# A change to a kernel

A Trainium2 kernel in raw Bass. Each change is traced through the code before it is run; then its result is given, and at the end why.

## The inputs

From the reference program:

~~~python
kernel_name = 'mk_conv_preact_d4_conv_nhwc96_04ac01'
~~~

The reference program's inputs, by name, type and shape:

~~~text
x: float32 [8, 64, 64, 96]
L0_conv_in_proj_w: float32 [384, 96]
L0_conv_conv_w: float32 [192, 1, 3, 3]
L0_conv_conv_b: float32 [192]
L0_conv_x_proj_w: float32 [152, 192]
L0_conv_dt_projs_w: float32 [768, 6]
L0_conv_A_logs: float32 [768, 16]
L0_conv_Ds: float32 [768]
L0_conv_dt_projs_bias: float32 [768]
L0_conv_norm_w: float32 [192]
L0_conv_norm_b: float32 [192]
L0_conv_out_proj_w: float32 [96, 192]
L1_conv_in_proj_w: float32 [384, 96]
L1_conv_conv_w: float32 [192, 1, 3, 3]
L1_conv_conv_b: float32 [192]
L1_conv_x_proj_weight: float32 [4, 38, 192]
L1_conv_dt_projs_weight: float32 [4, 192, 6]
L1_conv_dt_projs_bias: float32 [4, 192]
L1_conv_A_logs: float32 [768, 16]
L1_conv_Ds: float32 [768]
L1_conv_direction_Bs: float32 [4, 16]
L1_conv_pf_w1: float32 [32, 2]
L1_conv_pf_b1: float32 [32]
L1_conv_pf_w2: float32 [4, 32]
L1_conv_pf_b2: float32 [4]
L1_conv_ln_g: float32 [192]
L1_conv_ln_b: float32 [192]
L1_conv_out_proj_w: float32 [96, 192]
L2_conv_in_proj_w: float32 [384, 96]
L2_conv_conv_w: float32 [192, 1, 3, 3]
L2_conv_conv_b: float32 [192]
L2_conv_x_proj_weight: float32 [4, 38, 192]
L2_conv_dt_projs_weight: float32 [4, 192, 6]
L2_conv_dt_projs_bias: float32 [4, 192]
L2_conv_A_logs: float32 [768, 16]
L2_conv_Ds: float32 [768]
L2_conv_ln_gamma: float32 [192]
L2_conv_ln_beta: float32 [192]
L2_conv_out_proj_w: float32 [96, 192]
L3_conv_in_proj_w: float32 [384, 96]
L3_conv_conv_w: float32 [192, 1, 3, 3]
L3_conv_conv_b: float32 [192]
L3_conv_x_proj_weight: float32 [4, 38, 192]
L3_conv_dt_projs_weight: float32 [4, 192, 6]
L3_conv_dt_projs_bias: float32 [4, 192]
L3_conv_A_logs: float32 [768, 16]
L3_conv_Ds: float32 [768]
L3_conv_ln_gamma: float32 [192]
L3_conv_ln_beta: float32 [192]
L3_conv_out_proj_w: float32 [96, 192]
~~~

## The kernel

This version passes the check below. Parts that the changes do not touch are left out, as marked.

~~~python
from contextlib import ExitStack
import numpy as np
import concourse.bass as bass
from concourse import mybir
ALU = mybir.AluOpType
ACT = mybir.ActivationFunctionType
AX_X = mybir.AxisListType.X
F32 = mybir.dt.float32
F32R = mybir.dt.float32r
U32 = mybir.dt.uint32
P = 128
HH = WW = 64
L = HH * WW
DM = 96
DI = 192
DB = DI - P
K = 4
N = 16
R = 6
XD = R + 2 * N
G8 = P // N
UN = DI // G8
UA = P // G8
CH = 1024
NC = L // CH
SL = 512
NS = L // SL
BLK = L // P
RDA = 4
RH = 8
LEAD = 5
Z_AT = (6, 16)
ACT_STEPS = {6: [("soft", 0, 0)], 8: [("split", 2)], 9: [("soft", 0, 1)], 10: [("soft", 0, 2)], 11: [("soft", 0, 3)],
             12: [("soft", 0, 4)], 16: [("soft", 1, 0)], 17: [("soft", 1, 1)], 18: [("soft", 1, 2), ("split", 0)],
             19: [("soft", 1, 3)], 20: [("split", 1)], 21: [("soft", 1, 4)]}
REST_AT, DU_B_AT, OUT_A_AT = (10, 21), 6, 22
POOL_STEPS = {7: [("split", 2)], 10: [("soft", 0, 0)], 12: [("soft", 0, 1)], 14: [("soft", 0, 2)], 15: [("split", 0)],
              18: [("split", 1)], 22: [("soft", 1, 0)], 25: [("soft", 1, 1)]}
CREDIT = 32
PADW = WW + 2
LAYERS = [
# ... lines 42 to 46 left out
def unit_place(t):
    if t < UA:
        return True, t % 4, t // 4
    return False, (t - UA) % 2, (t - UA) // 2
def by_columns(ap):
    return ap.rearrange("p (h w) -> p w h", w=WW)
def span(i, n):
    return slice(i * n, (i + 1) * n) if isinstance(i, int) else bass.ds(i * n, n)
def by_order(spec):
    d = spec["dirs"]
    return list(range(K)) if d[0] == "g" else [d.index(kind) for kind in ("n", "rn", "w", "rw")]
def build(nc, B, layers, t_in, out):
    ctx = ExitStack()
    with ctx:
        def sb(name, shape, dt=F32):
            return ctx.enter_context(nc.sbuf_tensor(name, shape, dt))
        def sem(name):
            return ctx.enter_context(nc.semaphore(name))
        def dram(name, shape):
            return nc.dram_tensor(name, shape, F32, kind="Internal").ap()
# ... lines 67 to 73 left out
        w_in = sb("w_in", [DM, 2 * DI])
# ... lines 75 to 83 left out
        V_D, V_DTB, V_CB, V_G, V_B, V_DS = 0, 4, 8, 9, 10, 13
# ... lines 85 to 98 left out
        SHARED = 36 * CH
        with nc.sbuf_tensor("split_parts", [P, 12 * CH], F32R) as parts:
            pass
        arena = sb("arena", [P, SHARED])
        at = [0]
        def place(n, start=None):
            if start is not None:
                at[0] = start
            a = arena[:, at[0]:at[0] + n]
            at[0] += n
            return a
# ... lines 110 to 126 left out
        xdt = [place(L), place(L)]
        x_in = place(L)
        xn = place(PADW * PADW)
        xn_img = xn[0:DM, :].rearrange("p (h w) -> p h w", w=PADW)
        xdr = [place(L, 6 * L), place(L)]
        tok_x = place(BLK * DI, 2 * L)
        tok_g = [place(BLK * DI, 0)]
        permA, permB = zip(*[(place(L), place(L)) for _ in range(2)])
        xdt_tab = [place(L), place(L)]
        tok_g.append(place(BLK * DI))
        x_all = place(L, 7 * L)
        xg = place(L, 0)
        gates = place(L, 6 * L), place(L, 8 * L)
        sq = [place(2 * SL, 3 * L), place(2 * SL)]
        rs = [place(SL) for _ in range(3)]
        xout = [place(SL) for _ in range(2)]
        yin = [(place(L, 0), place(L)), (place(L), place(L))]
        tok_o = [place(BLK * DI), place(BLK * DI)]
        ytok = [place(BLK * DI, 0)] + [place(BLK * DI) for _ in range(K - 1)]
        xg_tab = place(L)
        gates_tab = place(L, 0), place(L)
        spread = place(4 * 4 * P, 0)
        cw_rows = place(9 * DI, 2048)
        coords = place(K * L, 4096)
        hid = [place(SL), place(SL)]
        logit = [place(4 * P) for _ in range(3)]
        red = [place(P) for _ in range(3)]
        ps = ctx.enter_context(nc.psum_tensor("banks", [P, 8, 512], F32))
        def bank(i, rows=P, cols=512, row0=0):
            return ps[row0:row0 + rows, i, 0:cols]
        ps_dt = ps[:, 0:2, :].rearrange("p a b -> p (a b)")
        ps_du = [ps[:, 2 + 2 * i:4 + 2 * i, :].rearrange("p a b -> p (a b)") for i in range(2)]
        ps_y = ps[:, 6:8, :].rearrange("p a b -> p (a b)")
        class Count:
            def __init__(self, c, m, k):
                self.c, self.m, self.k = (c, m, k) if not isinstance(c, int) else (None, 0, c * m + k)
            def __add__(self, n):
                return Count(self.c, self.m, self.k + n) if self.c is not None else Count(0, 0, self.k + n)
            def __sub__(self, n):
                return self + -n
            def __mul__(self, n):
                return Count(self.c, self.m * n, self.k * n) if self.c is not None else Count(0, 0, self.k * n)
        class Signal:
            def __init__(self, name, per, credit=CREDIT):
                self.h, self.per, self.credit = sem(name), per, credit
            def at(self, gb, n):
                b, g0 = gb
                n = n if isinstance(n, Count) else Count(0, 0, n)
                v = g0 * self.per + n.k + self.credit
                assert v >= 0
                if n.c is not None:
                    v = n.c * n.m + v
                return v if isinstance(b, int) else b * self.per + v
        CHK = K * NC
        CONV_ENDS = [4 * (i // 3) + (1, 2, 4)[i % 3] for i in range(3 * NS // 2)]
        const_in = sem("const_in")
        const_ok = sem("const_ok")
        wts_in = sem("wts_in")
        wts_ok = sem("wts_ok")
        init_dve = sem("init_dve")
        setup_dve = sem("setup_dve")
        setup_exp = sem("setup_exp")
# ... lines 189 to 191 left out
        x_ld = Signal("x_loaded", 16, 0)
# ... lines 193 to 209 left out
        dt_f = Signal("dt_spread", CHK * UN)
        du_f = Signal("du_spread", CHK * UN)
        ex = Signal("decay_ready", CHK * UN)
        dbu = Signal("dbu_ready", CHK * UN)
        sc = Signal("scanned", CHK * UN)
        ca = Signal("carry_kept", CHK * UN)
        pr = Signal("times_c", CHK * UN)
        yq = Signal("y_summed", CHK * 6)
        ev = Signal("y_out", CHK * 2)
        stA = Signal("yA_stored", CHK * 16, 0)
        stB = Signal("yB_stored", CHK * 16, 0)
        z_pe = Signal("z_ready", CHK * 2)
        z_act = Signal("z_taken", CHK * 2)
        sp_a = Signal("softplus_abs", CHK * 2)
        sp_e = Signal("softplus_exp", CHK * 2)
        sp_w = Signal("softplus_one_plus", CHK * 2)
        sp_l = Signal("softplus_log", CHK * 2)
        sp_r = Signal("softplus_rest", CHK * 2)
        sp_s = Signal("softplus_partial", CHK * 2)
        dt_ok = Signal("dt_ready", CHK * 2)
# ... lines 230 to 235 left out
        zz_pe = Signal("gate_summed", 3 * NS // 2)
        zz_act = Signal("gate_ready", 2 * NS)
        mu_pe = Signal("mean_ready", NS)
        yc = Signal("y_centred", NS)
        sq_act = Signal("squares_ready", NS)
        va_pe = Signal("variance_ready", NS)
        ln_act = Signal("log_variance", NS)
        rs_act = Signal("rstd_ready", NS)
        yn = Signal("y_normed", NS)
        af = Signal("y_affine", NS)
        gt = Signal("y_gated", NS)
        op_pe = Signal("out_projected", NS)
        xo = Signal("x_out", NS)
        xo_st = [Signal(f"x_stored{i}", NS // 2 * 16, 0) for i in range(2)]
        tk_pe = Signal("tokens_turned", BLK // 2)
        tk_cp = Signal("tokens_copied", BLK // 2)
        tk_st = Signal("tokens_stored", 4 * 16, 0)
        tg = [Signal(f"tokens_gathered{i}", K // 2 * BLK * 16, 0) for i in range(2)]
        pm_cpA = Signal("gatheredA_copied", K * NS)
        pm_cpB = Signal("gatheredB_copied", K * NS)
        ga_pe = Signal("gatheredA_turned", K * NS)
        gb_pe = Signal("gatheredB_turned", K * NS)
        yt_ld = [Signal(f"scan_y_loaded{i}", 2 * 32, 0) for i in range(2)]
# ... lines 259 to 270 left out
        def reverse(kind):
            return "r" in kind
        def stored(kind):
            return int("w" in kind)
        def place_of(c, kind):
            return c * -1 + (NC - 1) if reverse(kind) else c
        def x_tiles(tab, k):
            return (xs_one, xs_two)[k % 2 if tab else 0]
        def ln_eps(li, rows=P):
            return vecA[0:rows, 11:12] if layers[li]["eps"] == 1e-6 else vecA[0:rows, 12:13]
        def per_layer():
            for i, spec in enumerate(layers):
                yield i, spec, i * B, spec["dirs"][0] == "g"
        def loaded(eng, li, b, c, k):
            s, one = (ld_mix, (2 + 2 * K) * 16) if mixed[li] else (ld_all, 64)
            alike = sum(q == mixed[li] for q in mixed[:li])
            eng.wait_ge(s[k % 2].h, s[k % 2].at((b, alike * B), Count(c, 2 * one, (k // 2 + 1) * one)))
        def nxt(c, k):
            return (c, k + 1) if k < K - 1 else (c + 1, 0)
        def chunks(eng, body):
            with eng.Fori(0, NC - 1) as c:
                for k in range(K):
                    body(c, k, False)
            for k in range(K):
                body(NC - 1, k, k == K - 1)
        def uno(c, k, t):
            return Count(c, K * UN, k * UN + t)
        def cno(c, k):
            return Count(c, K, k)
        def passed(eng):
            eng.sem_inc(step_done[eng], 1)
        def credit(eng, *signals):
            for s in signals:
                eng.sem_inc(s.h, CREDIT)
        @block.sync
        def _(sp):
            sp.wait_ge(init_dve, 1)
            for dst, src in ((ident[:], t_in["c_ident"]), (spread, t_in["c_spread"]), (gather8[:], t_in["c_gather8"]),
                             (mean192[:], t_in["c_mean192"]), (mean3[:], t_in["c_mean3"]), (order[:], t_in["c_order"])):
                sp.dma_start(dst, src).then_inc(const_in, 16)
            for li, spec, g0, tab in per_layer():
                src_x = t_in["x"] if li == 0 else stream[li - 1]
                dst_x = out if li == len(layers) - 1 else stream[li]
                nm = spec["name"] + "_"
                if li:
                    for i in range(2):
                        sp.wait_ge(xo_st[i].h, xo_st[i].at((0, g0), 0))
                loads = [(w_in[:], t_in[nm + "in_proj_w"]),
                         (cw_rows[0:DM, :], t_in[nm + "conv_w"].unsqueeze(0).broadcast_to([DM, 9 * DI])),
                         (w_dt[0:R, :], t_in[nm + spec["dtw"]]), (a_neg[:], t_in[nm + "A_logs"]),
# ... lines 321 to 325 left out
                for j, k in enumerate(by_order(spec)):
                    for dst, rows in ((w_xpA, slice(0, P)), (w_xpB, slice(P, DI))):
                        loads.append((dst[:, j * XD:(j + 1) * XD], t_in[nm + spec["xproj"]][rows, k * XD:(k + 1) * XD]))
                if tab:
                    loads += [(dir_b[R:R + N, :], t_in[nm + "direction_Bs"]),
                              (coords[0:2, :], t_in["c_coords"]),
                              (pf[0:2, 0:32], t_in[nm + "pf_w1"]), (pf[0:32, 32:33], t_in[nm + "pf_b1"]),
                              (pf[0:32, 36:40], t_in[nm + "pf_w2"]),
                              (pf[:, 40:44], t_in[nm + "pf_b2"].unsqueeze(0).broadcast_to([P, K]))]
                for dst, src in loads:
                    sp.dma_start(dst, src).then_inc(wts_in, 16)
                sp.wait_ge(wts_ok, ready[li])
                with sp.Fori(0, B) as b:
                    gb, tb, nb = (b, g0), (b, 0), (b, g0 - B * sum(is_tab[:li]))
                    ld = ld_mix if mixed[li] else ld_all
                    def load(c, k):
                        par = k % 2
                        sp.wait_ge(z_pe.h, z_pe.at(gb, cno(c, k) * 2))
                        passed(sp)
                        kind = spec["dirs"][k]
                        cols = span(place_of(c, kind), CH)
                        sp.dma_start(rank[0:R, :], xd_d[k, 0:R, cols]).then_inc(ld_r.h, 16)
                        sp.wait_ge(ev.h, ev.at(gb, (cno(c, k) - 1) * 2))
                        passed(sp)
                        sp.wait_ge(pr.h, pr.at(gb, (cno(c, k) - 1) * UN))
                        passed(sp)
                        sp.wait_ge(du_ok.h, du_ok.at(gb, cno(c, k) * 2))
                        passed(sp)
                        src, (xA, xB) = k if tab else stored(kind), x_tiles(tab, k)
                        sp.dma_start(xA, xs_d[src, 0:P, cols]).then_inc(ld[par].h, 16)
                        sp.dma_start(xB[0:DB, :], xs_d[src, P:DI, cols]).then_inc(ld[par].h, 16)
                        for dst, row in ((bt[par], R), (ct[par], R + N)):
                            if mixed[li]:
                                for m in range(K):
                                    alike = reverse(spec["dirs"][m]) == reverse(kind)
                                    src = (xd_d if alike else xr_d)[m, row:row + N, cols].unsqueeze(1).broadcast_to([N, G8 // K, CH])
                                    sp.dma_start(dst[m:P:K, :], src).then_inc(ld[par].h, 16)
                            else:
                                src = xd_d[k, row:row + N, cols].unsqueeze(1).broadcast_to([N, G8, CH])
                                sp.dma_start(dst, src).then_inc(ld[par].h, 16)
                    sp.dma_start(x_in[0:DM, :], src_x[b]).then_inc(x_ld.h, 16)
                    if tab:
                        for q in range(4):
                            blocks = slice(q * BLK // 4, (q + 1) * BLK // 4)
                            sp.wait_ge(tk_cp.h, tk_cp.at(tb, (q + 1) * BLK // 8))
                            sp.dma_start(xtok_d.rearrange("(n p) d -> p n d", p=P)[:, blocks, :],
                                         tok_x.rearrange("p (n d) -> p n d", d=DI)[:, blocks, :]).then_inc(tk_st.h, 16)
                        for k in range(K):
                            sp.wait_ge(pm_dve.h, pm_dve.at(gb, k + 1))
                            sp.wait_ge(pm_act.h, pm_act.at(gb, k + 1))
# ... lines 376 to 403 left out
                    def body(c, k, last):
                        if not last:
                            load(*nxt(c, k))
                        if last:
                            sp.wait_ge(lo_ok.h, lo_ok.at(gb, CHK * 3))
                            passed(sp)
                            sp.dma_start(x_all[0:DM, :], src_x[b]).then_inc(x_again.h, 16)
                        if not tab:
                            return
                        cols = span(c, CH)
                        sp.wait_ge(ev.h, ev.at(gb, cno(c, k) * 2 + 1))
                        passed(sp)
                        sp.dma_start(y_d[k, 0:P, cols], yoA).then_inc(stA.h, 16)
                        sp.wait_ge(ev.h, ev.at(gb, cno(c, k) * 2 + 2))
                        passed(sp)
                        sp.dma_start(y_d[k, P:DI, cols], yoB[0:DB, :]).then_inc(stB.h, 16)
                    if tab or mixed[li]:
                        load(0, 0)
# ... lines 422 to 424 left out
                    if tab:
                        sp.wait_ge(stA.h, stA.at(tb, CHK * 16))
                        passed(sp)
                        sp.wait_ge(stB.h, stB.at(tb, CHK * 16))
                        passed(sp)
                        for k in range(K):
# ... lines 431 to 433 left out
                            sp.dma_start(yin[k % 2][1][0:DB, :], y_d[k, P:DI, :]).then_inc(yt_ld[k % 2].h, 16)
                        sp.wait_ge(yt_pe.h, yt_pe.at(tb, K * BLK // 2))
                        for k in range(K):
                            if k == 2:
                                for i in range(2, K):
                                    sp.wait_ge(ys_st[i].h, ys_st[i].at(tb, BLK * 16))
                            sp.wait_ge(ys_st[k].h, ys_st[k].at(tb, BLK * 16))
                            sp.dma_start(ytok[k].rearrange("p (n d) -> p n d", d=DI),
                                         ytok_d[k].rearrange("(n p) d -> p n d", p=P)).then_inc(yr_ld.h, 16)
                    for s in range(NS):
                        sp.wait_ge(xo.h, xo.at(gb, s + 1))
                        passed(sp)
                        sp.dma_start(dst_x[b][:, s * SL:(s + 1) * SL], xout[s % 2][0:DM, :]).then_inc(xo_st[s % 2].h, 16)
            for i in range(2):
                sp.wait_ge(xo_st[i].h, xo_st[i].at((0, len(layers) * B), 0))
        @block.tensor
        def _(pe):
            credit(pe, gn_pe, cv_pe, xp_pe, dt_f, du_f, yq, z_pe, zz_pe, mu_pe, va_pe, op_pe,
                   tk_pe, ga_pe, gb_pe, yt_pe, yb_pe)
            pe.wait_ge(const_ok, 1)
            for li, spec, g0, tab in per_layer():
                if tab:
                    pe.wait_ge(wts_in, 16 * counts[li])
                    for i in range(K * NS):
                        if i >= 2:
                            pe.wait_ge(setup_act, i - 1)
                        pe.matmul(bank(i % 2, 32), pf[0:2, 0:32], coords[0:2, i * SL:(i + 1) * SL],
                                  start=True, stop=True).then_inc(setup_pe, 1)
                        pe.wait_ge(setup_act, i + 1)
                        for q in range(4):
                            blk = 4 * i + q
                            mm = pe.matmul(ps[:, 2, 4 * blk:4 * blk + 4], hid[i % 2][0:32, q * P:(q + 1) * P],
                                           pf[0:32, 36:40], start=True, stop=True)
                        mm.then_inc(setup_pe, 1)
                pe.wait_ge(wts_ok, ready[li])
                with pe.Fori(0, B) as b:
                    gb, tb, nb = (b, g0), (b, 0), (b, g0 - B * sum(is_tab[:li]))
                    for i in range(2):
                        pe.wait_ge(gn_dve.h, gn_dve.at(gb, (9, 12)[i]))
                        pe.matmul(ps[0:DM, i, 0:1], mean3[:], gn_v[:, 3 * i:3 * i + 1], start=True, stop=True).then_inc(gn_pe.h, 1)
                    pe.wait_ge(gn_dve.h, gn_dve.at(gb, 13))
                    rows = SL // WW
                    def conv(i, outs):
                        if i >= 4:
                            pe.wait_ge(cv_act.h, cv_act.at(gb, CONV_ENDS[i - 4]))
                        for tap in range(9):
                            dy, dx = divmod(tap, 3)
                            for p0, m, d0, s in outs:
                                mm = pe.matmul(bank(i % 4, m, SL, p0), w_conv[:, tap * DI + d0:tap * DI + d0 + m],
                                               xn_img[:, s * rows + dy:s * rows + dy + rows, dx:dx + WW],
                                               start=tap == 0, stop=tap == 8)
                        mm.then_inc(cv_pe.h, 1)
                    def xproj(o, s, A, B):
                        i = o * NS + s
                        if i >= 4:
                            pe.wait_ge(xp_dve.h, xp_dve.at(gb, 2 * (i - 3)))
                        out_rows, w = bank(4 + i % 4, 2 * XD), slice(2 * o * XD, 2 * (o + 1) * XD)
                        pe.matmul(out_rows, w_xpA[:, w], A, start=True, stop=False)
                        pe.matmul(out_rows, w_xpB[:, w], B, start=False, stop=True).then_inc(xp_pe.h, 2)
                    def xproj_rows(pair):
                        pe.wait_ge(cv_act.h, cv_act.at(gb, CONV_ENDS[3 * pair + 2]))
                        for s in (2 * pair, 2 * pair + 1):
                            cols = slice(s * SL, (s + 1) * SL)
                            xproj(0, s, xcA[:, cols], xcB[0:DB, cols])
                    def to_tokens(pair):
                        pe.wait_ge(cv_act.h, cv_act.at(gb, CONV_ENDS[3 * pair + 2]))
                        per = BLK // NS
                        for i in range(pair * per, (pair + 1) * per):
                            if i >= 4:
                                pe.wait_ge(tk_cp.h, tk_cp.at(tb, i - 3))
                            for q in range(2):
                                blk = 2 * i + q
                                pe.transpose(ps[:, 4 + i % 4, q * DI:q * DI + P], xcA[:, blk * P:(blk + 1) * P], ident[:])
                                mm = pe.transpose(ps[:, 4 + i % 4, q * DI + P:(q + 1) * DI], xcB[0:DB, blk * P:(blk + 1) * P],
                                                  ident[0:DB, 0:DB])
                            mm.then_inc(tk_pe.h, 1)
                    for pair in range(NS // 2):
                        s = 2 * pair
# ... lines 512 to 524 left out
                    for k in range(K if tab else 0):
# ... lines 526 to 528 left out
                        for m in range(NS):
# ... lines 530 to 536 left out
                            for q in range(4):
                                blk = 4 * m + q
                                mm = pe.transpose(ps[:, m % 2, q * P:(q + 1) * P], tok_g[k % 2][:, blk * DI:blk * DI + P], ident[:])
                            mm.then_inc(ga_pe.h, 1)
                            passed(pe)
                            for q in range(4):
                                blk = 4 * m + q
                                mm = pe.transpose(ps[0:DB, 2 + m % 2, q * P:(q + 1) * P],
                                                  tok_g[k % 2][:, blk * DI + P:(blk + 1) * DI], ident[:])
                            mm.then_inc(gb_pe.h, 1)
                        a, bb = permA[k % 2], permB[k % 2]
                        pe.wait_ge(pm_dve.h, pm_dve.at(gb, k + 1))
                        pe.wait_ge(pm_act.h, pm_act.at(gb, k + 1))
                        for s in range(NS):
# ... lines 551 to 555 left out
                            pe.matmul(o, w_xpB[:, k * XD:(k + 1) * XD], bb[0:DB, s * SL:(s + 1) * SL],
                                      start=False, stop=True).then_inc(xp_pe.h, 1)
                    pe.wait_ge(xp_dve.h, xp_dve.at(gb, K * NS))
                    def z(c, k, half, spread_so_far):
                        if half == 0:
                            pe.wait_ge(ld_r.h, ld_r.at(gb, (cno(c, k) + 1) * 16))
                        d0, m = (0, P) if half == 0 else (P, DB)
                        pe.wait_ge(ex.h, ex.at(gb, spread_so_far))
                        for h in range(2):
                            mm = pe.matmul(ps_dt[0:m, h * SL:(h + 1) * SL], w_dt[:, k * DI + d0:k * DI + d0 + m],
                                           rank[:, h * SL:(h + 1) * SL], start=True, stop=True)
                        mm.then_inc(z_pe.h, 1)
                    def spread_rows(dst, tile, par, group, part):
                        for h in range(2):
                            for j, src in enumerate((hi[tile][par], lo[tile][par])):
                                v = (group * 4 + part) * P
                                mm = pe.matmul(dst[:, h * SL:(h + 1) * SL], spread_r[:, v:v + P],
                                               src[:, h * SL:(h + 1) * SL], start=j == 0, stop=j == 1)
                        return mm
                    def unit(c, k, t, z_before=None):
# ... lines 576 to 581 left out
                        for what in ("dt", "du") if z_before is None else ("du", "dt"):
# ... lines 583 to 587 left out
                            else:
                                pe.wait_ge(sc.h, sc.at(gb, u - 1))
                                spread_rows(ps_du[t % 2], "duA" if first else "mixB", k % 2,
                                            rg if first else 2 + rg, part).then_inc(du_f.h, 1)
                    def quad(c, k, m):
                        pe.wait_ge(pr.h, pr.at(gb, uno(c, k, 4 * m + 4)))
                        if m == 0:
                            pe.wait_ge(ev.h, ev.at(gb, cno(c, k) * 2))
                        if m == 4:
                            pe.wait_ge(ev.h, ev.at(gb, cno(c, k) * 2 + 1))
                        for h in range(2):
                            for t in range(4 * m, 4 * m + 4):
                                _, rg, part = unit_place(t)
                                mm = pe.matmul(ps_y[32 * rg:32 * rg + 32, h * SL:(h + 1) * SL],
                                               gather8[:, part * 32:(part + 1) * 32],
                                               state[t % RH][:, h * SL:(h + 1) * SL], start=part == 0, stop=part == 3)
                        mm.then_inc(yq.h, 1)
                    def body(c, k, last):
                        for t in range(LEAD, UN if last else UN + LEAD):
# ... lines 607 to 626 left out
                    if tab:
                        for i in range(K * BLK // 2):
# ... lines 629 to 635 left out
                            for q in range(2):
                                blk = 2 * m + q
                                pe.transpose(ps[:, i % 4, q * DI:q * DI + P], yin[k % 2][0][:, blk * P:(blk + 1) * P], ident[:])
                                mm = pe.transpose(ps[:, i % 4, q * DI + P:(q + 1) * DI],
                                                  yin[k % 2][1][0:DB, blk * P:(blk + 1) * P], ident[0:DB, 0:DB])
                            mm.then_inc(yt_pe.h, 1)
                        pe.wait_ge(yt_act.h, yt_act.at(tb, K * BLK // 2))
                        pe.wait_ge(yr_ad.h, yr_ad.at(tb, 3))
                        for i in range(2 * NS):
# ... lines 645 to 648 left out
                            for q in range(4):
                                blk = 4 * m + q
                                c0, w = (0, P) if half == 0 else (P, DB)
                                mm = pe.transpose(ps[0:w, i % 4, q * P:(q + 1) * P],
                                                  ytok[0][:, blk * DI + c0:blk * DI + c0 + w], ident[:])
                            mm.then_inc(yb_pe.h, 1)
                        pe.wait_ge(yb_cp.h, yb_cp.at(tb, 2 * NS))
                    pe.wait_ge(xg_ok.h, xg_ok.at(gb, 1))
                    pe.wait_ge(ex.h, ex.at(gb, CHK * UN))
                    xg_now = xg_tab if tab else xg
                    for i in range(3 * NS // 2):
                        pair, j = divmod(i, 3)
                        if i >= 2:
                            pe.wait_ge(zz_act.h, zz_act.at(gb, CONV_ENDS[i - 2]))
                        s = 2 * pair + (j == 1)
                        for p0, m, d0, q in ([(0, P, DI, s)] if j < 2 else [(0, DB, DI + P, s), (DB, DB, DI + P, s + 1)]):
                            mm = pe.matmul(bank(i % 2, m, SL, p0), w_in[:, d0:d0 + m], xg_now[0:DM, q * SL:(q + 1) * SL],
                                           start=True, stop=True)
                        mm.then_inc(zz_pe.h, 1)
                    pe.wait_ge(ev.h, ev.at(gb, CHK * 2))
                    pe.wait_ge(sc.h, sc.at(gb, CHK * UN))
                    for s in range(NS + 3):
                        if s < NS:
                            if s >= 2:
                                pe.wait_ge(yc.h, yc.at(gb, s - 1))
                            cols = slice(s * SL, (s + 1) * SL)
                            pe.matmul(bank(6 + s % 2), mean192[:], y_sum[0][:, cols], start=True, stop=False)
                            pe.matmul(bank(6 + s % 2), mean192[0:DB, :], y_sum[1][0:DB, cols],
                                      start=False, stop=True).then_inc(mu_pe.h, 1)
                        v = s - 1
                        if 0 <= v < NS:
                            pe.wait_ge(sq_act.h, sq_act.at(gb, v + 1))
                            if v >= 2:
                                pe.wait_ge(ln_act.h, ln_act.at(gb, v - 1))
                            pe.matmul(bank(2 + v % 2), mean192[:], sq[v % 2][:, 0:SL], start=True, stop=False)
                            pe.matmul(bank(2 + v % 2), mean192[0:DB, :], sq[v % 2][0:DB, SL:2 * SL],
                                      start=False, stop=True).then_inc(va_pe.h, 1)
                        o = s - 3
                        if 0 <= o < NS:
                            pe.wait_ge(gt.h, gt.at(gb, o + 1))
                            if o >= 2:
                                pe.wait_ge(xo.h, xo.at(gb, o - 1))
                            cols = slice(o * SL, (o + 1) * SL)
                            pe.matmul(bank(4 + o % 2, DM), w_outA[:], y_sum[0][:, cols], start=True, stop=False)
                            pe.matmul(bank(4 + o % 2, DM), w_outB[:], y_sum[1][0:DB, cols],
                                      start=False, stop=True).then_inc(op_pe.h, 1)
                    pe.wait_ge(xo.h, xo.at(gb, NS))
        @block.scalar
        def _(act):
            credit(act, gn_act, cv_act, pm_act, pm_cpB, ys0, ex, ca, z_act, sp_a, sp_e, sp_w, sp_l, hi_ok,
                   zz_act, sq_act, ln_act, rs_act, af, yt_act)
            for li, spec, g0, tab in per_layer():
                act.wait_ge(wts_in, 16 * counts[li])
                act.activation(a_neg[:], a_neg[:], ACT.Exp).then_inc(setup_exp, 1)
                if tab:
                    for i in range(K * NS):
                        act.wait_ge(setup_pe, 2 * i + 1)
                        if i >= 2:
                            act.wait_ge(setup_pe, 2 * (i - 1))
                        act.activation(hid[i % 2][0:32, :], bank(i % 2, 32), ACT.Gelu, bias=pf[0:32, 32:33]).then_inc(setup_act, 1)
                    act.wait_ge(setup_dve, 3)
                    act.activation(logit[1], logit[1], ACT.Exp).then_inc(setup_exp, 1)
                act.wait_ge(wts_ok, ready[li])
                with act.Fori(0, B) as b:
# ... lines 713 to 746 left out
                    def decays(c, k, t):
                        u = uno(c, k, t)
                        act.wait_ge(dt_f.h, dt_f.at(gb, u + 1))
                        act.wait_ge(sc.h, sc.at(gb, u - RDA + 1))
                        act.activation(decay[(t) % RDA], ps_dt, ACT.Exp,
                                       scale=a_neg[:, k * UN + t:k * UN + t + 1]).then_inc(ex.h, 1)
                    def keep(c, k, t):
                        act.wait_ge(sc.h, sc.at(gb, uno(c, k, t) + 1))
                        end = 0 if reverse(spec["dirs"][k]) else CH - 1
                        act.activation(carry[:, k * UN + t:k * UN + t + 1], state[t % RH][:, end:end + 1],
                                       ACT.Copy).then_inc(ca.h, 1)
# ... lines 758 to 781 left out
                    def split(c, k, i):
                        s = (dt_ok, du_ok, du_ok)[i]
                        act.wait_ge(s.h, s.at(gb, cno(c, k) * 2 + (1, 1, 2)[i]))
                        act.activation(hi[("dtA", "duA", "mixB")[i]][k % 2], (rz[0], az[0], rz[1])[i], ACT.Copy).then_inc(hi_ok.h, 1)
# ... lines 786 to 820 left out
                    if tab:
# ... lines 822 to 830 left out
                            ins.then_inc(yt_act.h, 1)
                        act.wait_ge(yb_cp.h, yb_cp.at(tb, 2 * NS))
                    act.wait_ge(pr.h, pr.at(gb, CHK * UN))
                    for i in range(3 * NS // 2):
                        act.wait_ge(zz_pe.h, zz_pe.at(gb, i + 1))
                        pair, j = divmod(i, 3)
                        zA, zB = gates_tab if tab else gates
                        for p0, m, dst, s in ([(0, P, zA, 2 * pair + j)] if j < 2 else
                                              [(q * DB, DB, zB, 2 * pair + q) for q in range(2)]):
                            act.activation(dst[0:m, s * SL:(s + 1) * SL], bank(i % 2, m, SL, p0), ACT.Silu).then_inc(zz_act.h, 1)
                    act.preload_act_table_set("natural_log_exp_and_others")
                    for s in range(NS + 2):
                        if s < NS:
                            act.wait_ge(yc.h, yc.at(gb, s + 1))
                            if s >= 2:
                                act.wait_ge(va_pe.h, va_pe.at(gb, s - 1))
                            cols = slice(s * SL, (s + 1) * SL)
                            act.activation(sq[s % 2][:, 0:SL], y_sum[0][:, cols], ACT.Square)
                            act.activation(sq[s % 2][0:DB, SL:2 * SL], y_sum[1][0:DB, cols], ACT.Square).then_inc(sq_act.h, 1)
                        v = s - 1
                        if 0 <= v < NS:
                            act.wait_ge(va_pe.h, va_pe.at(gb, v + 1))
                            if v >= 3:
                                act.wait_ge(yn.h, yn.at(gb, v - 2))
                            act.activation(rs[v % 3], bank(2 + v % 2), ACT.Ln, bias=ln_eps(li)).then_inc(ln_act.h, 1)
                            act.wait_ge(ln_act.h, ln_act.at(gb, v + 1))
                            act.activation(rs[v % 3], rs[v % 3], ACT.Exp, scale=-0.5).then_inc(rs_act.h, 1)
# ... lines 858 to 866 left out
        def _(dve):
# ... lines 868 to 877 left out
            for li, spec, g0, tab in per_layer():
                dve.wait_ge(wts_in, 16 * counts[li])
                dve.tensor_tensor(w_conv[:].rearrange("p (t d) -> p t d", d=DI),
                                  cw_rows[0:DM, :].rearrange("p (t d) -> p t d", d=DI),
                                  w_in[:, 0:DI].unsqueeze(1).broadcast_to([DM, 9, DI]), ALU.mult).then_inc(wts_ok, 1)
                exps = li + 1 + sum(is_tab[:li])
                dve.wait_ge(setup_exp, exps)
# ... lines 885 to 898 left out
                    dve.tensor_reduce(red[1], lg[1], AX_X, ALU.add).then_inc(setup_dve, 1)
                    dve.wait_ge(setup_dve, 4)
                    dve.reciprocal(red[2], red[1]).then_inc(setup_dve, 1)
                    dve.wait_ge(setup_dve, 5)
                    for k in range(K):
                        dve.tensor_tensor(w_pos[:, k * BLK:(k + 1) * BLK], lg[1][:, k * BLK:(k + 1) * BLK, k],
                                          red[2][:, k * BLK:(k + 1) * BLK], ALU.mult).then_inc(wts_ok, 1)
                with dve.Fori(0, B) as b:
                    gb, tb, nb = (b, g0), (b, 0), (b, g0 - B * sum(is_tab[:li]))
                    dve.wait_ge(x_ld.h, x_ld.at(gb, 16))
                    for s in range(NS):
                        dve.bn_stats(gn_s[:, 6 * s:6 * s + 6], x_in[0:DM, s * SL:(s + 1) * SL]).then_inc(gn_dve.h, 1)
                    dve.wait_ge(gn_dve.h, gn_dve.at(gb, 8))
                    passed(dve)
                    dve.bn_aggr(gn_v[:, 0:2], gn_s[:]).then_inc(gn_dve.h, 1)
                    dve.wait_ge(gn_dve.h, gn_dve.at(gb, 9))
                    dve.wait_ge(gn_pe.h, gn_pe.at(gb, 1))
                    dve.tensor_tensor(gn_v[:, 2:3], gn_v[:, 0:1], ps[0:DM, 0, 0:1], ALU.subtract).then_inc(gn_dve.h, 1)
                    dve.tensor_copy(gn_v[:, 4:5], ps[0:DM, 0, 0:1]).then_inc(gn_dve.h, 1)
# ... lines 918 to 927 left out
                    if tab:
                        for k in range(K):
# ... lines 930 to 933 left out
                            for m in range(NS):
                                dve.wait_ge(ga_pe.h, ga_pe.at(tb, k * NS + m + 1))
                                dve.tensor_copy(permA[k % 2][:, m * SL:(m + 1) * SL], bank(m % 2)).then_inc(pm_cpA.h, 1)
                            dve.wait_ge(pm_cpA.h, pm_cpA.at(tb, (k + 1) * NS))
                            dve.sem_inc(pm_dve.h, 1)
# ... lines 939 to 959 left out
                    def unit(c, k, t):
# ... lines 961 to 970 left out
                        dve.tensor_tensor_scan(state[t % RH][:, way], decay[t % RDA][:, way], ps_du[t % 2][:, way], carry[:, col:col + 1],
                                               ALU.mult, ALU.add).then_inc(sc.h, 1)
                    def out_y(c, k, half):
                        n, m, kind = cno(c, k), (P, DB)[half], spec["dirs"][k]
# ... lines 975 to 987 left out
                    def rest(c, k, half):
                        n, m = cno(c, k) * 2 + half, (P, DB)[half]
                        dve.wait_ge(sp_w.h, sp_w.at(gb, n + 1))
                        dve.scalar_tensor_tensor(az[half][0:m, :], wz[0:m, :], -1.0, az[half][0:m, :], ALU.add, ALU.subtract).then_inc(sp_r.h, 1)
                    def du_b(c, k):
                        dve.wait_ge(dt_ok.h, dt_ok.at(gb, cno(c, k) * 2 + 2))
                        loaded(dve, li, b, c, k)
                        dve.tensor_tensor(rz[1][DB:P, :], rz[1][0:DB, :], x_tiles(tab, k)[1][0:DB, :], ALU.mult).then_inc(du_ok.h, 1)
                    def norm_again(dst):
                        dve.wait_ge(x_again.h, x_again.at(gb, 16))
                        dve.wait_ge(du_f.h, du_f.at(gb, (CHK - 1) * UN))
                        dve.tensor_scalar(dst[0:DM, :], x_all[0:DM, :], gn_v[:, 4:5], gn_v[:, 7:8],
                                          ALU.subtract, ALU.mult).then_inc(xg_ok.h, 1)
                    def body(c, k, last):
                        for t in range(LEAD, UN if last else UN + LEAD):
# ... lines 1003 to 1013 left out
                            if t == OUT_A_AT:
                                out_y(c, k, 0)
                            if last and t == 16 and not tab:
                                norm_again(xg)
                        out_y(c, k, 1)
                    rest(0, 0, 0)
                    rest(0, 0, 1)
                    for t in range(LEAD):
                        unit(0, 0, t)
                    chunks(dve, body)
                    if tab:
                        dve.wait_ge(yr_ld.h, yr_ld.at(tb, K * 16))
                        norm_again(xg_tab)
                        dve.tensor_tensor(ytok[0], ytok[0], ytok[1], ALU.add).then_inc(yr_ad.h, 1)
                        dve.tensor_tensor(ytok[2], ytok[2], ytok[3], ALU.add).then_inc(yr_ad.h, 1)
                        dve.wait_ge(yr_ad.h, yr_ad.at(tb, 2))
                        dve.tensor_tensor(ytok[0], ytok[0], ytok[2], ALU.add).then_inc(yr_ad.h, 1)
                        dve.wait_ge(yr_ad.h, yr_ad.at(tb, 3))
                        for i in range(2 * NS):
                            m, half = divmod(i, 2)
                            w = (P, DB)[half]
                            dve.wait_ge(yb_pe.h, yb_pe.at(tb, i + 1))
                            dve.tensor_copy(y_sum[half][0:w, m * SL:(m + 1) * SL], bank(i % 4, w)).then_inc(yb_cp.h, 1)
                    dve.wait_ge(ev.h, ev.at(gb, CHK * 2))
                    for s in range(NS + 4):
                        if s < NS:
                            dve.wait_ge(mu_pe.h, mu_pe.at(gb, s + 1))
                            cols = slice(s * SL, (s + 1) * SL)
                            for m, yy in ((P, y_sum[0]), (DB, y_sum[1])):
                                ins = dve.tensor_tensor(yy[0:m, cols], yy[0:m, cols], bank(6 + s % 2, m), ALU.subtract)
                            ins.then_inc(yc.h, 1)
                        v = s - 2
# ... lines 1046 to 1052 left out
                        if 0 <= o < NS:
                            dve.wait_ge(op_pe.h, op_pe.at(gb, o + 1))
                            dve.wait_ge(xo_st[o % 2].h, xo_st[o % 2].at(gb, o // 2 * 16))
                            dve.tensor_tensor(xout[o % 2][0:DM, :], x_all[0:DM, o * SL:(o + 1) * SL], bank(4 + o % 2, DM), ALU.add).then_inc(xo.h, 1)
        @block.gpsimd
        def _(pool):
            credit(pool, xz, pr, sp_s, dt_ok, du_ok, lo_ok, gt)
            pool.wait_ge(const_in, 96)
            for li, spec, g0, tab in per_layer():
                pool.wait_ge(wts_ok, ready[li])
                with pool.Fori(0, B) as b:
# ... lines 1064 to 1079 left out
                    def unit(c, k, t):
                        pool.wait_ge(ca.h, ca.at(gb, uno(c, k, t) + 1))
                        pool.tensor_tensor(state[t % RH], state[t % RH], ct[k % 2], ALU.mult).then_inc(pr.h, 1)
                    def soft(c, k, half, step):
                        m, n = (P, DB)[half], cno(c, k) * 2 + half
# ... lines 1085 to 1095 left out
                    def split(c, k, i):
                        tile = ("dtA", "duA", "mixB")[i]
                        pool.wait_ge(hi_ok.h, hi_ok.at(gb, cno(c, k) * 3 + i + 1))
                        pool.tensor_tensor(lo[tile][k % 2], (rz[0], az[0], rz[1])[i], hi[tile][k % 2].bitcast(F32),
                                           ALU.subtract).then_inc(lo_ok.h, 1)
                    def body(c, k, last):
                        for t in range(LEAD, UN if last else UN + LEAD):
                            if t < UN:
                                unit(c, k, t)
                            else:
                                unit(*nxt(c, k), t - UN)
                            for what, *args in POOL_STEPS.get(t, ()):
                                if args == [2]:
                                    split(c, k, 2)
                                elif not last:
                                    (soft if what == "soft" else split)(*nxt(c, k), *args)
# ... lines 1112 to 1128 left out
                    for s in range(NS):
                        pool.wait_ge(af.h, af.at(gb, s + 1))
                        pool.wait_ge(zz_act.h, zz_act.at(gb, 2 * NS))
                        cols = slice(s * SL, (s + 1) * SL)
                        for m, yy, zz in zip((P, DB), y_sum, gates_tab if tab else gates):
# ... lines 1134 to 1197 left out
def kernel(**inputs):
# ... lines 1199 to 1202 left out
    for name, a in {**{n: laid_out(n, v) for n, v in inputs.items()}, **constants()}.items():
        arrays["in_" + name] = a
        t_in[name] = nc.dram_tensor("in_" + name, a.shape, mybir.dt.from_np(a.dtype), kind="ExternalInput").ap()
    B = arrays["in_x"].shape[0]
    out = nc.dram_tensor("out_x", [B, DM, L], F32, kind="ExternalOutput").ap()
# ... lines 1208 to 1211 left out
~~~

## The check

Each version is built for the chip and then run in the instruction-level simulator with its race detector on. The run must end, and the outputs must be finite and agree with the reference within bounds. A version can fail by a data race, a semaphore race, a deadlock, NaN or inf, wrong values, a read of memory that it has not written, or a refusal by the build. The simulator fills memory that was never written with NaN and refuses most reads of bytes that still belong to an earlier tile.

## Change 1, to the kernel above

~~~diff
--- before.py
+++ after.py
@@ -136,15 +136,15 @@
         tok_g.append(place(BLK * DI))
         x_all = place(L, 7 * L)
         xg = place(L, 0)
-        gates = place(L, 6 * L), place(L, 8 * L)
+        gates = place(L), place(L)
         sq = [place(2 * SL, 3 * L), place(2 * SL)]
         rs = [place(SL) for _ in range(3)]
         xout = [place(SL) for _ in range(2)]
         yin = [(place(L, 0), place(L)), (place(L), place(L))]
         tok_o = [place(BLK * DI), place(BLK * DI)]
         ytok = [place(BLK * DI, 0)] + [place(BLK * DI) for _ in range(K - 1)]
+        gates_tab = place(L, 0), place(L)
         xg_tab = place(L)
-        gates_tab = place(L, 0), place(L)
         spread = place(4 * 4 * P, 0)
         cw_rows = place(9 * DI, 2048)
         coords = place(K * L, 4096)
@@ -335,7 +335,9 @@
                 for dst, src in loads:
                     sp.dma_start(dst, src).then_inc(wts_in, 16)
                 sp.wait_ge(wts_ok, ready[li])
-                with sp.Fori(0, B) as b:
+                def x_of(b):
+                    sp.dma_start(x_in[0:DM, :], src_x[b]).then_inc(x_ld.h, 16)
+                def element(b, last_one):
                     gb, tb, nb = (b, g0), (b, 0), (b, g0 - B * sum(is_tab[:li]))
                     ld = ld_mix if mixed[li] else ld_all
                     def load(c, k):
@@ -363,7 +365,6 @@
                             else:
                                 src = xd_d[k, row:row + N, cols].unsqueeze(1).broadcast_to([N, G8, CH])
                                 sp.dma_start(dst, src).then_inc(ld[par].h, 16)
-                    sp.dma_start(x_in[0:DM, :], src_x[b]).then_inc(x_ld.h, 16)
                     if tab:
                         for q in range(4):
                             blocks = slice(q * BLK // 4, (q + 1) * BLK // 4)
@@ -440,10 +441,19 @@
                             sp.wait_ge(ys_st[k].h, ys_st[k].at(tb, BLK * 16))
                             sp.dma_start(ytok[k].rearrange("p (n d) -> p n d", d=DI),
                                          ytok_d[k].rearrange("(n p) d -> p n d", p=P)).then_inc(yr_ld.h, 16)
+                    if not last_one:
+                        sp.wait_ge(pr.h, pr.at(gb, CHK * UN))
+                        passed(sp)
+                        x_of(b + 1)
                     for s in range(NS):
                         sp.wait_ge(xo.h, xo.at(gb, s + 1))
                         passed(sp)
                         sp.dma_start(dst_x[b][:, s * SL:(s + 1) * SL], xout[s % 2][0:DM, :]).then_inc(xo_st[s % 2].h, 16)
+                x_of(0)
+                if B > 1:
+                    with sp.Fori(0, B - 1) as b:
+                        element(b, False)
+                element(B - 1, True)
             for i in range(2):
                 sp.wait_ge(xo_st[i].h, xo_st[i].at((0, len(layers) * B), 0))
         @block.tensor
@@ -658,11 +668,13 @@
                     xg_now = xg_tab if tab else xg
                     for i in range(3 * NS // 2):
                         pair, j = divmod(i, 3)
-                        if i >= 2:
-                            pe.wait_ge(zz_act.h, zz_act.at(gb, CONV_ENDS[i - 2]))
+                        if i == 2:
+                            pe.wait_ge(sc.h, sc.at(gb, CHK * UN - 1))
+                        if i >= 4:
+                            pe.wait_ge(zz_act.h, zz_act.at(gb, CONV_ENDS[i - 4]))
                         s = 2 * pair + (j == 1)
                         for p0, m, d0, q in ([(0, P, DI, s)] if j < 2 else [(0, DB, DI + P, s), (DB, DB, DI + P, s + 1)]):
-                            mm = pe.matmul(bank(i % 2, m, SL, p0), w_in[:, d0:d0 + m], xg_now[0:DM, q * SL:(q + 1) * SL],
+                            mm = pe.matmul(bank(i % 4, m, SL, p0), w_in[:, d0:d0 + m], xg_now[0:DM, q * SL:(q + 1) * SL],
                                            start=True, stop=True)
                         mm.then_inc(zz_pe.h, 1)
                     pe.wait_ge(ev.h, ev.at(gb, CHK * 2))
@@ -677,6 +689,8 @@
                                       start=False, stop=True).then_inc(mu_pe.h, 1)
                         v = s - 1
                         if 0 <= v < NS:
+                            if v == 0:
+                                pe.wait_ge(zz_act.h, zz_act.at(gb, 2 * NS))
                             pe.wait_ge(sq_act.h, sq_act.at(gb, v + 1))
                             if v >= 2:
                                 pe.wait_ge(ln_act.h, ln_act.at(gb, v - 1))
@@ -837,7 +851,7 @@
                         zA, zB = gates_tab if tab else gates
                         for p0, m, dst, s in ([(0, P, zA, 2 * pair + j)] if j < 2 else
                                               [(q * DB, DB, zB, 2 * pair + q) for q in range(2)]):
-                            act.activation(dst[0:m, s * SL:(s + 1) * SL], bank(i % 2, m, SL, p0), ACT.Silu).then_inc(zz_act.h, 1)
+                            act.activation(dst[0:m, s * SL:(s + 1) * SL], bank(i % 4, m, SL, p0), ACT.Silu).then_inc(zz_act.h, 1)
                     act.preload_act_table_set("natural_log_exp_and_others")
                     for s in range(NS + 2):
                         if s < NS:
@@ -1023,12 +1037,12 @@
                     chunks(dve, body)
                     if tab:
                         dve.wait_ge(yr_ld.h, yr_ld.at(tb, K * 16))
-                        norm_again(xg_tab)
                         dve.tensor_tensor(ytok[0], ytok[0], ytok[1], ALU.add).then_inc(yr_ad.h, 1)
                         dve.tensor_tensor(ytok[2], ytok[2], ytok[3], ALU.add).then_inc(yr_ad.h, 1)
                         dve.wait_ge(yr_ad.h, yr_ad.at(tb, 2))
                         dve.tensor_tensor(ytok[0], ytok[0], ytok[2], ALU.add).then_inc(yr_ad.h, 1)
                         dve.wait_ge(yr_ad.h, yr_ad.at(tb, 3))
+                        norm_again(xg_tab)
                         for i in range(2 * NS):
                             m, half = divmod(i, 2)
                             w = (P, DB)[half]
~~~

### Trace

1. Hunks in order.
 - Layout: `gates` leaves 6L and 8L for the two places after `xg`. `gates_tab` is placed before `xg_tab`, so `xg_tab` moves.
 - Sync: the loop body becomes `element(b, last_one)`. The `x_in` load becomes `x_of`, issued once before the loop and then for b+1 after `pr` reaches CHK*UN. The last element is peeled. This touches `x_ld`, `x_in` and `step_done`.
 - PE gates: banks `i % 4` instead of `i % 2`, with a `sc` wait at i == 2 and `zz_act` waits from i == 4.
 - PE variance: a `zz_act` wait at v == 0.
 - ACT: Silu reads bank `i % 4`.
 - DVE: `norm_again(xg_tab)` moves behind the three `ytok` additions.

2. Addresses, with L = 4096, CH = 1024 and the arena 9L long. `x_all` is [7L,8L) and `xg` is [0,L). New `gates` are [L,2L) and [2L,3L). `sq` is [3L,3.5L), `rs` is [3.5L,15872), and `xout` is 15872..16896. `BLK*DI` = 6144 = 1.5L, so `ytok` lies at 0, 1.5L, 3L and 4.5L, ending at 6L. `tok_o` is [4L,7L). `xg_tab` was [6L,7L). `gates_tab` keeps [0,2L), and `xg_tab` is now [2L,3L). No new place passes 9L.

3. Do non-table gates overwrite live data in [L,3L)? Columns 0..12*CH match the F32R `split_parts` size, that is, the hi and lo tiles. ACT writes gates after `act.wait_ge(pr.h, pr.at(gb, CHK * UN))` and `zz_pe`. The last product needs `ca`, then `sc`, then `du_f` and `ex`, so all spreads have read the parts. The gates are also disjoint from `xg`, which PE is still reading, and from `sq` and `x_all`. This overlap is closed.

4. Does `xg_tab` at [2L,3L) hit `ytok[1]`, which is [1.5L,3L)? The first addition reads `ytok[1]`. Then come `yr_ad` 2, the third addition and `dve.wait_ge(yr_ad.h, yr_ad.at(tb, 3))`, and only then `norm_again`. All DMA writes of `ytok` are covered by `yr_ld` at K*16. PE transposes read only `ytok[0]`, [0,1.5L), which is disjoint. `yin[1]` began at 2L, but the reload waits `yt_pe` in full. ACT writes `gates_tab` after `yb_cp` 2*NS, when `ytok[0]` has been read. Leaving `xg_tab` at its old place in the DVE order would have been a race; the move prevents it.

5. Does moving `norm_again` make a cycle? PE needs `yr_ad` 3 for its transposes and `xg_ok` only after `yb_cp` 2*NS. DVE issues `norm_again` before the copies. Its inputs `x_again` and `du_f` do not depend on those transposes. No cycle.

6. Gate banks. `ps_dt` is banks 0-1, `ps_du[0]` is 2-3 and `ps_du[1]` is 4-5. UN = 24, so the last unit t = 23 uses banks 4-5 and t = 22 uses 2-3. The matmuls i = 0, 1 write banks 0 and 1 after `ex` CHK*UN. At i = 2 the wait `sc` CHK*UN-1 says unit 22 of the last chunk has been scanned, so banks 2-3 are free. Unit 23 may still be read from banks 4-5, which gates do not use. In the table branch banks 0-3 were read by the copies, and PE waits `yb_cp` 2*NS.

7. Gate counts. `CONV_ENDS` runs 1,2,4,5,6,8,9,10,12,13,14,16. At i = 4 the wait is 1, which is ACT's read of i = 0 in bank 0. At i = 6 it is 4, meaning both reads of i = 2. At i = 11 it is CONV_ENDS[7] = 10, meaning i = 7 in bank 3. ACT uses the same `i % 4`. Each wait releases precisely the bank reused.

8. Bank 2 is written again by the variance matmul at v = 0, while gates i = 10, 11 used banks 2 and 3. The new wait is `zz_act` at 2*NS = 16, the total. ACT finishes all Silus before its first square and needs only `zz_pe` for them, so PE does not block them. Mean uses 6-7 and projection 4-5. No collision or deadlock.

9. Next element's PSUM use: PE ends with `xo` NS, which depends on `gt` and hence on the reads of the variance banks by Ln. The early `x_ld` does not pass this wait, so the conv banks stay safe.

10. Sync loop counts. `x_of(0)` gives 16, and element b adds the load for b+1 for b = 0..B-2, so B loads in total and `x_ld.at(gb, 16)` = 16*(g0+b)+16 is met exactly once per element. The peeled call passes an int b, and `Signal.at` returns `b * self.per + v` for it. Slices such as `dst_x[b]` accept it. With B = 1 the loop is skipped. In the loop `b + 1` is an index expression, like `c + 1` in `nxt`. `step_done` gains B-1 increments; no printed line waits on it.

11. Does the prefetch into `x_in` overwrite live bytes? The line before `xdt` is left out, so its start is not printed. The hunk clears [6L,7L) in both branches (`gates[0]` and `xg_tab` both leave it), consistent with `x_in` there. That is an inference. Under it, `xn` is 7L..33028, inside the arena. In the tail nothing printed uses [6L,7L): `ytok` ends at 6L, and `tok_o` has been stored, since all four `ys_st` waits stand before the prefetch.

12. Chunk-time tenants of [6L,7L) in the non-table branch: if `state` lay there, the gather matmuls read it after `pr`, and the sync wait does not cover them. The former ACT write there waited `zz_pe` too, and PE completes matmuls in order, so the old version does not settle it. `x_all` is loaded at the start of the last chunk, so 28..32 CH hold neither `state` nor `decay`. Twelve columns of CH for `decay` and `state` fit at 12..24, leaving 24..28 for tiles such as `bt` and `ct`, which are dead after the last `pr`. The placing lines are left out; printed lines give no contradiction.

13. What did the old `x_ld` imply? It was issued after `xo` NS of the previous element; now it is not. DVE itself follows its own final `xo`: `bn_stats` writes `gn_s` after its last tail work, with the usual count waits. PE waits `gn_dve`, hence DVE's tail. Normalising into `xn` needs the statistics, so also follows DVE's reads of `x_all`.

14. The exception is any early zeroing of `xn` over `x_all` (the pool credits `xz`). The pool's opening lines are left out. If they wait on `x_ld` alone, the zeroing could meet DVE's last read of `x_all`. If they wait on `xo`, it is ordered. Nothing printed shows the former, and zeroing has no natural need of `x_in`.

15. Semaphores and DRAM: `src_x[b + 1]` is another slab from `dst_x[b]`, and a new layer's first load still follows both `xo_st` waits. The added `pr` wait has one producing engine, whose next-element increments require the prefetch itself. No semaphore race is seen.

16. Weighing: the printed changes to banks, counts and overlays close. The riskiest access is the prefetch DMA into `x_in`, resting on `sp.wait_ge(pr.h, pr.at(gb, CHK * UN))` and on the vacated [6L,7L). The residual risk is a data race through unseen placement or the pool's opening wait. The forecast is a pass.

Verdict before the run: it passes the check (chance of passing: 71 in 100).

### Result

The version failed with a data race.

~~~text
RaceCondition: Single-core race (core 0)
WRITE(arena) without proper synchronization with prior op READ(arena) that updates x_stored1 to 64, but this WRITE only waited on x_stored1 >= 48. The prior op is SDMA packets on HWDGE queue of SP (qSPDynamicHW) engines 0,1,2,3,4,5,6,7,8,9,10,11,12,13,14,15 (#128 on engine 0).
Prior Instruction I-485 :  SP DMACopy out=[dt.float32@stream0_set:R[SP_tmp_483][[4096, 96], [1, 512]], R64[SP_bcreg1_lo:SP_bcreg1_hi]] in=[dt.float32@arena_set+16384:[[36864, 96], [1, 512]], R64[SP_bcreg1_lo:SP_bcreg1_hi]] queue=qSPDynamicHW mode=Copy oob_is_err=True cce_op=AluOpType.bypass single_packet=False ant_dge_precooked=True  update:S[x_stored1]+=16
Current Instruction I-28870 : DVE TensorCopy out=[dt.float32@arena_set+16384:[[36864, 76], [1, 512]]] in=[dt.float32@banks_set+2048:[[4096, 76], [1, 512]]]  update:S[xproj_copied]+=2
~~~

## Trying a fix

The message pairs the SP store of `xout[1]` (I-485, raising `x_stored1` to 64) with a DVE copy from bank 4 to arena column 16384 (I-28870), counted in `xproj_copied`. `xout` starts at 15872, so `xout[1]` is at 16384, which is also 4L. The copy's 76 rows are 2*XD: likely `xdt[0]`, two L-wide places before the `x_in` inferred at 6L. DVE's last wait on `x_stored1`, at o = 7, asks for 48. Formerly the next `x_in` load followed all stores on SP's queue, so its writes came after their reads in each ring, and `x_ld` proved the reads. `x_of(b + 1)` now precedes the stores. DVE must wait for both completed store counts. At the element's head this also covers `permA[1]`, which spans both `xout` tiles, and keeps the prefetch early.

~~~diff
--- before.py
+++ after.py
@@ -920,4 +920,6 @@
                 with dve.Fori(0, B) as b:
                     gb, tb, nb = (b, g0), (b, 0), (b, g0 - B * sum(is_tab[:li]))
+                    for i in range(2):
+                        dve.wait_ge(xo_st[i].h, xo_st[i].at(gb, 0))
                     dve.wait_ge(x_ld.h, x_ld.at(gb, 16))
                     for s in range(NS):
~~~

Each store signal gains 64 per element, so `at(gb, 0)` names exactly the stores of all earlier elements, and is 0 at first. The statistics, convolution and projection of the next element then follow both store signals. The stores wait only on `xo` of their own element, so no cycle appears; the next increments depend on this wait. The remaining risk is another ordering that the early `x_ld` lost, in the table layer or in left-out lines. Chance of passing: 82 in 100.

The patched version read memory that it had not written, or went out of bounds.

~~~text
RuntimeError: Attempt to read data for sbuf tensor arena (id: 32) accessed memory that's potentially conflicting with
  - split_parts (line 100, 
~~~

### A second try, on top of the first

The run no longer shows the `xout` race; another fault, which it hid, shows now. An arena read met bytes owned by `split_parts`, columns 0 to 3L; the message is cut, so the reading instruction is unknown. The change's `element(B - 1, True)` passes an integer b. `Signal.at` ends with `return v if isinstance(b, int) else b * self.per + v`, so an integer b adds nothing: step 10 misreads this. Formerly the only integers were 0. The peeled element's waits therefore ask for g0's counts, already met for B > 1. SP runs ahead of the other engines, and its DMAs likely read such arena columns too early. Integer elements must add b*per. Doing it in `at` covers gb, tb and nb together and leaves b = 0 and the loops unchanged.

~~~diff
--- before.py
+++ after.py
@@ -173,5 +173,5 @@
                 b, g0 = gb
                 n = n if isinstance(n, Count) else Count(0, 0, n)
-                v = g0 * self.per + n.k + self.credit
+                v = (g0 + (b if isinstance(b, int) else 0)) * self.per + n.k + self.credit
                 assert v >= 0
                 if n.c is not None:
~~~

With b = B - 1 every SP wait of the peeled element names the same count as the former loop did, chunk terms included, since `n.c * n.m` is added afterwards. Calls with b = 0 or a loop index keep their values, so no wait changes on another engine. The remaining risk lies in the prefetch itself: the table branch and the left-out lines may have relied on the late load, and those stretches may not have run yet. Chance of passing: 85 in 100.

The patched version passed the check.

The run confirms the two hunks together, though not on a chip: DVE's wait supplies the store order, and `at` now counts an integer element. The integer hunk was not run alone, and which SP transfer ran early is a guess. The lines that make the 76-row copy are left out, so its target `xdt[0]` is inferred, and that no other call passes a nonzero integer element was read from the printed calls only. The faults are cured, with the prefetch kept. The head wait is somewhat wide: it also holds back `bn_stats`, which does not write `xout`, so that overlap with the last stores is given up.

## Why change 1 failed

For the first fault, the deciding rule is that within one ring a later packet's write comes after an earlier packet's read. The Trainium skill adds that a DMA's semaphore increment is a strongly ordered write, landing after every earlier write of that SDMA engine. Load and stores both span 96 rows, so each uses 16 engines. Before the change, queue position and the `x_ld` wait thus protected `xout`.

The second fault has its own rule: a wait on a cumulative semaphore orders the current element's work only if its threshold includes the elements already finished. Before the change SP's b was a loop index in each element, so `b * self.per` was in the sum.

A chip lacks both orders too: the store could send overwritten bytes to `stream0`, and in the peeled element SP's transfers could run before their producers. The intervening norm and convolution may usually hide the first (not run).

The trace in hindsight. Step 13 went wrong. It asked "What did the old `x_ld` imply?" and answered only with issue after `xo` NS and DVE's own order. `xo` says `xout` was written; it does not say the store has read it.

Step 2 had already placed `xout` at 15872..16896. Step 11's inference that `x_in` is [6L,7L) puts the two `xdt` places just before it, so the first begins inside `xout`. Joining those facts gives the race. DVE's printed waits on `xo_st` ask for an element's full count at o = 0 and 1 of the next element's tail, which is too late.

Step 10 went wrong as well. It said that `Signal.at` returns `b * self.per + v` for an integer b, while the printed line returns `v` there. Evaluating one wait with b = B - 1 and B > 1 shows the missing term. The patched version supplies it.

Step 16 ranked the `x_in` prefetch target as the riskiest access, whereas the harm lay in what the moved load had ordered and in the thresholds of the peeled element. Its sentence that the printed changes to counts close falls with step 10. The messages do not contradict steps 6 to 8 on the gate banks.

To carry over. When a DMA is moved ahead of others on its queue, list every wait on its semaphore and check what that wait was proving about earlier DMAs, such as their reads of a source, especially where a later stage reuses the stores' source buffer. When a loop iteration is peeled, evaluate each helper with the constant index: a branch written for a constant 0 may drop the index.
